# A change to a kernel

A Trainium2 kernel in Tile. Each change is traced through the code before it is run; then its result is given, and at the end why.

## The inputs

From the reference program:

~~~python
kernel_name = 'mk_recurrent_d1_jaxref_r4_987214'
_drawn_inputs = setup_inputs
def setup_inputs(seed: int=0):
    np.random.seed(seed)
    _w = jnp.asarray
    def _L0_attn_setup():
        import jax, jax.numpy as jnp
        import numpy as np
        import math
        FACTOR = 1
        key = jax.random.key(seed)
        x = jax.random.normal(key, (8, 128, 1024), dtype=jnp.float32)
        return {'x': x}
    _L0_attn_in = _L0_attn_setup()
    def _L0_ffn_setup():
        import jax, jax.numpy as jnp
        import numpy as np
        LORA_SCALING = 1.0 / 2.0
        def _qlora_linear(x, wq, A, B):
            w = jnp.tile(wq, (1, 4))
            base = x @ w.T
            lora = x @ A.T @ B.T
            return base + lora * LORA_SCALING
        key = jax.random.key(seed)
        ks = jax.random.split(key, 10)
        d, h, r = (1024, 2752, 2)
        return {'x': jax.random.normal(ks[0], (16, 1, d), dtype=jnp.float32), 'w1q': jax.random.normal(ks[1], (h, d // 4), dtype=jnp.float32) * 0.02, 'a1': jax.random.normal(ks[2], (r, d), dtype=jnp.float32) * 0.02, 'b1': jax.random.normal(ks[3], (h, r), dtype=jnp.float32) * 0.02, 'w3q': jax.random.normal(ks[4], (h, d // 4), dtype=jnp.float32) * 0.02, 'a3': jax.random.normal(ks[5], (r, d), dtype=jnp.float32) * 0.02, 'b3': jax.random.normal(ks[6], (h, r), dtype=jnp.float32) * 0.02, 'w2q': jax.random.normal(ks[7], (d, h // 4), dtype=jnp.float32) * 0.02, 'a2': jax.random.normal(ks[8], (r, h), dtype=jnp.float32) * 0.02, 'b2': jax.random.normal(ks[9], (d, r), dtype=jnp.float32) * 0.02}
    _L0_ffn_in = _L0_ffn_setup()
    _d = {'L0_attn_x': _L0_attn_in['x'], 'L0_ffn_w1q': _L0_ffn_in['w1q'], 'L0_ffn_a1': _L0_ffn_in['a1'], 'L0_ffn_b1': _L0_ffn_in['b1'], 'L0_ffn_w3q': _L0_ffn_in['w3q'], 'L0_ffn_a3': _L0_ffn_in['a3'], 'L0_ffn_b3': _L0_ffn_in['b3'], 'L0_ffn_w2q': _L0_ffn_in['w2q'], 'L0_ffn_a2': _L0_ffn_in['a2'], 'L0_ffn_b2': _L0_ffn_in['b2']}
    _x0 = _d['L0_attn_x']
    _d['L0_attn_x'] = jax.random.normal(jax.random.fold_in(jax.random.key(seed), 1), (2, 2048, 1024), dtype=_x0.dtype)
    del _x0
    return _d
def setup_inputs(seed=0):
    import zlib
    import numpy as np
    out = dict(_drawn_inputs(seed))
    spreads = {}
    factors = {'L0_ffn_a1': 8.0,
     'L0_ffn_b1': 8.0,
     'L0_ffn_a3': 8.0,
     'L0_ffn_b3': 8.0,
     'L0_ffn_a2': 8.0,
     'L0_ffn_b2': 8.0}
    for name, (base, spread) in spreads.items():
        noise = np.random.default_rng([zlib.crc32(name.encode()), seed]).standard_normal(out[name].shape)
        drawn = base * np.exp(spread * noise) if base else spread * noise
        out[name] = jnp.asarray(drawn.astype(out[name].dtype))
    for name, factor in factors.items():
        out[name] = (out[name] * factor).astype(out[name].dtype)
    return out
~~~

## The kernel

This version passes the check below.

~~~python
from contextlib import ExitStack
import concourse.bass as bass
import concourse.tile as tile
from concourse import mybir
from concourse._compat import with_exitstack
from concourse.masks import make_identity
F32 = mybir.dt.float32
U32 = mybir.dt.uint32
I32 = mybir.dt.int32
AF = mybir.ActivationFunctionType
ALU = mybir.AluOpType
L = 1024
H = 2752
Q1 = L // 4
Q2 = H // 4
TOP = 6
EPS = 1e-5
P = 128
RT = 4
NR = RT * P
NC = 6
NL = 129
FULL = 5
REST = Q2 - FULL * P
QF = FULL * P
MID = 2 * FULL
STEPS = MID + 1 + RT
ROLLS = 5
LEAD = 4
@with_exitstack
def block_kernel(ctx: ExitStack, tc: tile.TileContext, x, w13t, w0t, w5t, w2t, a13, b13, b5, a2t, tf, ti, pick, out):
    nc = tc.nc
    rows = x.shape[0]
    macros = rows // NR
    def pool(name, bufs, space=None):
        kw = {} if space is None else {"space": space}
        return ctx.enter_context(tc.tile_pool(name=name, bufs=bufs, **kw))
    const = pool("const", 1)
    p1 = pool("p1", 1)
    p2 = pool("p2", 2)
    p3 = pool("p3", 3)
    p5 = pool("p5", ROLLS)
    small = pool("small", 3)
    keep = pool("keep", 9)
    dram = pool("dram", 9, bass.MemoryType.DRAM)
    ps = pool("ps", 2, bass.MemoryType.PSUM)
    psf = pool("psf", 5, bass.MemoryType.PSUM)
    psu = pool("psu", 1, bass.MemoryType.PSUM)
    def bank(name):
        return ps.tile([P, 512], F32, tag="ps", name=name)
    def full(name):
        return psf.tile([P, 512], F32, tag="psf", name=name)
    ident = const.tile([P, P], F32)
    base = const.tile([P, 1], I32)
    basef = const.tile([P, 1], F32)
    mhalf = const.tile([P, 1], F32)
    tf_sb = const.tile([P, 8, P], F32)
    ti_sb = const.tile([P, 6, NL], F32)
    w13_sb = const.tile([P, FULL, 8, 2, P], F32)
    w5_sb = const.tile([P, 2, 4, P], F32)
    w2_sb = const.tile([P, NC, L], F32)
    b5_sb = const.tile([P, P], F32)
    b13_sb = const.tile([P, FULL, 8], F32)
    a2_sb = const.tile([P, 4 * NC, 2], F32)
    a13_sb = const.tile([P, 8, 32], F32)
    pick_sb = const.tile([P, P], F32)
    minus = const.tile([P, 1], F32)
    b = const.tile([P, 513], F32, name="b")
    def constants():
        nc.gpsimd.memset(mhalf, -0.5)
        nc.gpsimd.memset(minus, -1.0)
        nc.gpsimd.memset(minus[0:1, :], 0.0)
        nc.gpsimd.memset(b[:, 512:513], 0.0)
        make_identity(nc, ident)
        nc.gpsimd.iota(base, pattern=[[0, 1]], base=0, channel_multiplier=2 * L)
    def fold_b(b, bcs):
        at = lambda first, par, n: bass.AP(b.tensor, b.offset + first, [list(b.ap[0]), [par, 2], [n, P]])
        nc.gpsimd.tensor_tensor(bcs[:, 0:2, :], at(0, 1, 2), at(512, -1, -2), ALU.subtract)
        nc.gpsimd.tensor_tensor(bcs[:, 2:4, :], at(2, -1, 2), at(510, 1, -2), ALU.add)
    def lessen(w, w0):
        nc.vector.scalar_tensor_tensor(w(0), w0, minus, w(0), ALU.mult, ALU.add)
        nc.gpsimd.tensor_tensor(w(1), w(1), w0, ALU.subtract)
    def fold_a(a, yc, rest):
        half = lambda lo: a[:, lo : lo + 256].rearrange("p (n o) -> p o n", o=2)
        nc.vector.scalar_tensor_tensor(yc[:, 0:2, :], half(0), rest, half(256), ALU.subtract, ALU.add)
        nc.vector.tensor_tensor(yc[:, 2:4, :], half(0), half(256), ALU.subtract)
    def fold_lora(nat):
        pairs = p1.tile([P, 2, 8, 4], F32, tag="e2", name="a_pairs")
        nc.gpsimd.tensor_tensor(pairs, nat[:, 0], nat[:, 1], ALU.add)
        nc.gpsimd.memset(a13_sb, 0.0)
        whole = p1.tile([P, 8, 4], F32, tag="o2", name="a_whole")
        nc.gpsimd.tensor_tensor(whole[:, :2], pairs[:, 0, :2], pairs[:, 1, :2], ALU.add)
        nc.gpsimd.tensor_tensor(whole[:, 2:], pairs[:, 0, 2:], pairs[:, 1, 2:], ALU.subtract)
        nc.scalar.activation(a13_sb[:, :, :4], whole, AF.Copy, scale=0.125)
    class Corr:
        def __init__(self, m):
            self.m, self.x, self.scratch, self.parts, self.lag, self.w = m, {}, {}, {}, {}, None
        def load(self, r, pool=None, tag="x"):
            row = (self.m * RT + r) * P
            self.x[r] = (pool or p3).tile([P, L], F32, tag=tag, name=f"x_{self.m}_{r}")
            nc.sync.dma_start(self.x[r], x[row : row + P, :])
        def stats(self, r):
            n, xt = f"{self.m}_{r}", self.x[r]
            stats = small.tile([P, 2, 6], F32, tag="stats", name=f"stats_{n}")
            for h in range(2):
                nc.vector.bn_stats(stats[:, h, :], xt[:, h * 512 : (h + 1) * 512])
            mv = small.tile([P, 2], F32, tag="mv", name=f"mv_{n}")
            nc.vector.bn_aggr(mv, stats)
            var = small.tile([P, 1], F32, tag="var", name=f"var_{n}")
            nc.vector.tensor_scalar(var, mv[:, 1:2], EPS, None, ALU.add)
            rstd = small.tile([P, 1], F32, tag="rstd", name=f"rstd_{n}")
            nc.gpsimd.tensor_tensor(rstd, var, mhalf, ALU.pow)
            shift = small.tile([P, 1], F32, tag="shift", name=f"shift_{n}")
            nc.gpsimd.tensor_scalar(shift, mv[:, 0:1], rstd, -1.0, ALU.mult, ALU.mult)
            self.parts[r] = (shift, rstd)
        def norm(self, r, tags=("yc", "bcs")):
            n, xt = f"{self.m}_{r}", self.x[r]
            shift, rstd = self.parts[r]
            rest = small.tile([P, 1], F32, tag="rest", name=f"rest_{n}")
            nc.scalar.activation(xt, xt, AF.Identity, bias=shift, scale=rstd, accum_out=rest)
            nc.gpsimd.tensor_scalar(rest, rest, 1.0 / Q1, None, ALU.mult)
            a = p1.tile([P, 512], F32, tag="a", name=f"a_{n}")
            yc = p1.tile([P, 4, P], F32, tag=tags[0], name=f"yc_{n}")
            bcs = p1.tile([P, 4, P], F32, tag=tags[1], name=f"bcs_{n}")
            nc.vector.tensor_tensor(a, xt[:, :512], xt[:, 512:], ALU.add)
            fold_a(a, yc, rest)
            nc.gpsimd.tensor_tensor(b[:, :512], xt[:, :512], xt[:, 512:], ALU.subtract)
            fold_b(b[:, :], bcs)
            self.parts[r] = (yc, bcs)
        def save(self, r):
            scr = dram.tile([P, 2 * L], F32, tag="scr", name=f"scr_{self.m}_{r}")
            xt = self.x.pop(r)
            nc.sync.dma_start(scr[:, :L], xt)
            nc.sync.dma_start(scr[:, L:], xt)
            self.scratch[r] = scr
        def turn(self, r):
            m = self.m
            if r == 0:
                self.yT = p2.tile([P, 2, NR], F32, tag="yT", name=f"yT_{m}")
                self.cT = p1.tile([P, 2, NR], F32, tag="cT", name=f"cT_{m}")
                self.bT = p1.tile([P, 4, NR], F32, tag="bT", name=f"bT_{m}")
            cols = slice(r * P, (r + 1) * P)
            for i, src in enumerate(self.parts.pop(r)):
                t = bank(f"t{i}_{m}_{r}")
                for k in range(4):
                    nc.tensor.transpose(t[:, k * P : (k + 1) * P], src[:, k, :], ident)
                t3 = t.rearrange("p (k n) -> p k n", k=4)
                if i == 0:
                    nc.scalar.copy(self.yT[:, :, cols], t3[:, 0:2, :])
                    nc.scalar.copy(self.cT[:, :, cols], t3[:, 2:4, :])
                else:
                    nc.scalar.copy(self.bT[:, :, cols], t3)
        def lora_sum(self):
            acc = bank(f"ua_{self.m}")
            src = [self.yT[:, k, :] for k in range(2)] + [self.cT[:, k, :] for k in range(2)]
            src += [self.bT[:, k, :] for k in range(4)]
            for half in range(2):
                for g in range(4):
                    k = 4 * half + g
                    nc.tensor.matmul(
                        acc[32 * g : 32 * g + 32, :], lhsT=a13_sb[:, k, :], rhs=src[k], start=(half == 0), stop=(half == 1)
                    )
            self.some = p1.tile([P, NR], F32, tag="us", name=f"us_{self.m}")
            nc.scalar.copy(self.some, acc)
        def lora_spread(self):
            acc = bank(f"u_{self.m}")
            nc.tensor.matmul(acc, lhsT=pick_sb, rhs=self.some, start=True, stop=True)
            self.u = p1.tile([P, NR], F32, tag="u", name=f"u_{self.m}")
            nc.scalar.copy(self.u, acc)
        def lora_rows(self):
            rows = dram.tile([4, NR], F32, tag="rows", name=f"rows_{self.m}")
            nc.sync.dma_start(rows, self.u[0:4, :])
            self.yU = p1.tile([P, NR], F32, tag="yU", name=f"yU_{self.m}")
            nc.sync.dma_start(self.yU[1:, :], self.yT[1:, 0, :])
            nc.sync.dma_start(self.yU[0:1, :], self.u[2:3, :])
            nc.sync.dma_start(self.yT[0:1, 0, :], self.u[0:1, :])
            self.second = p1.tile([P, 2, NR], F32, tag="second", name=f"second_{self.m}")
            for i in range(2):
                nc.sync.dma_start(
                    self.second[:, i, :], bass.AP(rows.tensor, rows.offset + (2 * i + 1) * NR, [[0, P], [1, NR]])
                )
        def power(self, g, bank=bank):
            m = self.m
            src = (self.yT, self.cT, self.bT[:, 0:2, :], self.bT[:, 2:4, :])[g]
            e, o = bank(f"fe_{m}_{g}"), bank(f"fo_{m}_{g}")
            nc.tensor.matmul(e, lhsT=tf_sb[:, 2 * g, :], rhs=src[:, 0, :], start=True, stop=True)
            nc.tensor.matmul(o, lhsT=tf_sb[:, 2 * g + 1, :], rhs=src[:, 1, :], start=True, stop=True)
            if g == 0:
                self.pwy = p1.tile([P, 2, NR], F32, tag="pwy", name=f"pwy_{m}")
                to = self.pwy
            else:
                to = src
            ec = p1.tile([P, NR], F32, tag="ec", name=f"ec_{m}_{g}")
            e2 = p1.tile([P, NR], F32, tag="e2", name=f"e2_{m}_{g}")
            o2 = p1.tile([P, NR], F32, tag="o2", name=f"o2_{m}_{g}")
            nc.scalar.copy(ec, e)
            nc.scalar.activation(e2, e, AF.Square)
            nc.scalar.activation(o2, o, AF.Square)
            nc.vector.tensor_tensor(to[:, 1, :], ec, o, ALU.mult)
            nc.gpsimd.tensor_tensor(to[:, 0, :], e2, o2, ALU.add)
            if g == 3:
                nc.gpsimd.tensor_tensor(self.bT[:, 0:2, :], self.bT[:, 0:2, :], to, ALU.add)
        def lags(self, r):
            n = f"{self.m}_{r}"
            cols = slice(r * P, (r + 1) * P)
            pw = [t[:, k, cols] for t in (self.pwy, self.cT, self.bT) for k in range(2)]
            even, odd = bank(f"e_{n}"), bank(f"o_{n}")
            for acc, parts in ((odd, (2,)), (even, (0, 1))):
                for par in range(2):
                    for g in parts:
                        k = 2 * g + 1 - par
                        nc.tensor.matmul(
                            acc[:, par * NL : (par + 1) * NL], lhsT=pw[k], rhs=ti_sb[:, k, :],
                            start=(g == parts[0]), stop=(g == parts[-1]),
                        )
            oc = p1.tile([P, 2 * NL], F32, tag="oc", name=f"oc_{n}")
            nc.scalar.copy(oc, odd[:, : 2 * NL])
            corr = p1.tile([P, L], F32, tag="corr", name=f"corr_{n}")
            lag_at = lambda first, par, step, count: bass.AP(
                corr.tensor, corr.offset + first, [list(corr.ap[0]), [par, 2], [step, count]]
            )
            by_par = lambda t, count: t.rearrange("p (o n) -> p o n", o=2)[:, :, :count]
            nc.vector.tensor_tensor(
                lag_at(1, -1, 2, P), by_par(even[:, : 2 * NL], P), by_par(oc, P), ALU.add
            )
            nc.vector.tensor_tensor(
                lag_at(511, 1, -2, P), by_par(even[:, : 2 * NL], P), by_par(oc, P), ALU.subtract
            )
            nc.vector.tensor_tensor(corr[:, 256:257], even[:, 2 * NL - 1 : 2 * NL], oc[:, 2 * NL - 1 : 2 * NL], ALU.add)
            nc.scalar.copy(corr[:, 513:], bass.AP(corr.tensor, corr.offset + 511, [list(corr.ap[0]), [-1, 511]]))
            return corr
        def search(self, r, corr):
            n = f"{self.m}_{r}"
            if r == 0:
                self.top = small.tile([P, RT, 8], F32, tag="top", name=f"top_{self.m}")
            nc.vector.max(self.top[:, r, :], corr)
            where = small.tile([P, 8], U32, tag="where", name=f"where_{n}")
            nc.vector.max_index(where, self.top[:, r, :], corr)
            lag = keep.tile([P, 8], U32, tag="lag", name=f"lag_{n}")
            nc.vector.tensor_scalar(lag, where, float(L - 1), basef, ALU.min, ALU.add)
            self.lag[r] = lag
        def weights(self):
            m, top = self.m, self.top
            e = small.tile([P, RT, TOP], F32, tag="e", name=f"e6_{m}")
            total = small.tile([P, RT], F32, tag="total", name=f"total_{m}")
            first = bass.AP(top.tensor, top.offset, [list(top.ap[0]), [8, RT], [0, TOP]])
            nc.vector.tensor_tensor(e, top[:, :, :TOP], first, ALU.subtract)
            nc.scalar.activation(e, e, AF.Exp)
            nc.vector.reduce_sum(total, e, mybir.AxisListType.X)
            nc.vector.reciprocal(total, total)
            self.w = small.tile([P, RT, TOP], F32, tag="w", name=f"w_{m}")
            each = bass.AP(total.tensor, total.offset, [list(total.ap[0]), [1, RT], [0, TOP]])
            nc.vector.tensor_tensor(self.w, e, each, ALU.mult)
    class Gathers:
        def __init__(self):
            self.ready, self.flying, self.s = [], [], {}
        def add(self, st, r):
            self.ready += [(st, r, k) for k in range(TOP)]
        def begin(self):
            while self.ready and len(self.flying) < LEAD:
                st, r, k = self.ready.pop(0)
                g = p5.tile([P, L], F32, tag="roll", name=f"roll_{st.m}_{r}_{k}")
                nc.gpsimd.indirect_dma_start(
                    out=g, out_offset=None, in_=st.scratch[r].rearrange("p (n o) -> (p n) o", o=1),
                    in_offset=bass.IndirectOffsetOnAxis(ap=st.lag[r][:, k : k + 1], axis=0),
                )
                self.flying.append((st, r, k, g))
        def sum(self, count):
            for _ in range(count):
                if not self.flying:
                    self.begin()
                st, r, k, g = self.flying.pop(0)
                w = st.w[:, r, k : k + 1]
                if k == 0:
                    s = self.s[st.m, r] = p3.tile([P, L], F32, tag="s", name=f"s_{st.m}_{r}")
                    nc.scalar.activation(s, g, AF.Copy, scale=w)
                else:
                    s = self.s[st.m, r]
                    nc.vector.scalar_tensor_tensor(s, g, w, s, ALU.mult, ALU.add)
    class Ffn:
        def __init__(self, m, st):
            self.m, self.st = m, st
            self.zs, self.late, self.accs = {}, [], {}
        def start(self):
            self.zf = [p1.tile([P, NR], F32, tag=f"zf{c}", name=f"zf_{self.m}_{c}") for c in range(NC)]
            self.u2 = psu.tile([P, NR], F32, tag="u2", name=f"u2_{self.m}")
        def seed(self, i, which=(0, 1)):
            if i >= 4 * FULL:
                return
            c, j = divmod(i, 4)
            for wi in which:
                acc = full(f"gu_{self.m}_{c}_{j}_{wi}")
                q = 2 * j + wi
                nc.scalar.activation(acc, self.st.second[:, wi, :], AF.Copy, scale=b13_sb[:, c, q : q + 1])
                self.accs.setdefault(i, []).append(acc)
        def a2(self, c, zs, rows):
            for j, z in enumerate(zs):
                nc.tensor.matmul(
                    self.u2[32 * j : 32 * j + 2, :], lhsT=a2_sb[:rows, 4 * c + j, :], rhs=z[:rows, :],
                    start=(c == 0), stop=(c == FULL),
                )
        def flush(self):
            while self.late:
                self.late.pop(0)()
        def up(self, c, pair, mid, half):
            zs, zf, st = self.zs.setdefault(c, []), self.zf[c], self.st
            for jj in range(2):
                j = 2 * pair + jj
                accs = self.accs.pop(4 * c + j)
                for wi, acc in enumerate(accs):
                    for k in range(2):
                        y = (st.yT[:, 0, :], st.yU)[wi] if k == 0 else st.yT[:, 1, :]
                        nc.tensor.matmul(
                            acc, lhsT=w13_sb[:, c, 2 * j + wi, k, :], rhs=y, start=False, stop=(k == 1),
                            skip_group_check=True,
                        )
                z = p5.tile([P, NR], F32, tag="z", name=f"z_{self.m}_{c}_{j}")
                nc.scalar.activation(z, accs[0], AF.Silu)
                self.seed(4 * c + j + 2)
                nc.vector.tensor_tensor(z, z, accs[1], ALU.mult)
                zs.append(z)
                if j == 1:
                    nc.gpsimd.tensor_tensor(zf, zs[0], zs[1], ALU.add)
                elif j > 1:
                    nc.gpsimd.tensor_tensor(zf, zf, z, ALU.add)
                if jj == 0:
                    self.flush()
                    mid()
                    half()
            if pair == 1:
                self.late.append(lambda: self.a2(c, zs, P))
        def up_rest(self, mid, half):
            accs = []
            for j in range(4):
                acc = full(f"gu_{self.m}_{FULL}_{j}")
                for k in range(2):
                    nc.tensor.matmul(acc, lhsT=w5_sb[:, k, j, :], rhs=self.st.yT[:, k, :], start=(k == 0), stop=False)
                accs.append(acc)
                if j == 1:
                    self.flush()
                    mid()
                    half()
            for j, acc in enumerate(accs):
                at = slice(32 * j, 32 * j + 4)
                nc.tensor.matmul(acc, lhsT=b5_sb[at, :], rhs=self.st.u[at, :], start=False, stop=True)
            zs = self.zs[FULL] = []
            for j, acc in enumerate(accs):
                z = p5.tile([P, NR], F32, tag="z", name=f"z_{self.m}_{FULL}_{j}")
                nc.scalar.activation(z[:64, :], acc[:64, :], AF.Silu)
                nc.vector.tensor_tensor(z[:64, :], z[:64, :], acc[64:, :], ALU.mult)
                zs.append(z)
            self.late.append(lambda: self.a2(FULL, zs, 64))
            last = self.zf[FULL]
            nc.gpsimd.tensor_tensor(last[:64, :], zs[0][:64, :], zs[1][:64, :], ALU.add)
            nc.gpsimd.tensor_tensor(last[:64, :], last[:64, :], zs[2][:64, :], ALU.add)
            nc.vector.tensor_tensor(last[:64, :], last[:64, :], zs[3][:64, :], ALU.add)
        def lora_mid(self):
            self.flush()
            last = self.zf[FULL]
            for j in range(4):
                nc.vector.scalar_tensor_tensor(
                    last[0:2, :], self.u2[32 * j : 32 * j + 2, :], 0.5, last[0:2, :], ALU.mult, ALU.add
                )
            nc.scalar.copy(last[64:, :], last[:64, :])
        def down(self, r, mid, half):
            row = (self.m * RT + r) * P
            xs = []
            for d in range(2):
                xt = p2.tile([P, 512], F32, tag="x2", name=f"x2_{self.m}_{r}_{d}")
                nc.sync.dma_start(xt, x[row : row + P, d * 512 : (d + 1) * 512])
                xs.append(xt)
            accs = [full(f"y_{self.m}_{r}_{d}") for d in range(2)]
            rc = slice(r * P, (r + 1) * P)
            for d, acc in enumerate(accs):
                for c in range(FULL):
                    nc.tensor.matmul(
                        acc, lhsT=self.zf[c][:, rc], rhs=w2_sb[:, c, d * 512 : (d + 1) * 512], start=(c == 0), stop=False
                    )
                if d == 0:
                    if r == 0:
                        self.lora_mid()
                    mid()
                    half()
            for d, acc in enumerate(accs):
                at = slice(64 * d, 64 * d + 64)
                nc.tensor.matmul(
                    acc, lhsT=self.zf[FULL][at, rc], rhs=w2_sb[at, FULL, d * 512 : (d + 1) * 512], start=False, stop=True
                )
            return accs, xs
        def out(self, r, accs, xs, s):
            row = (self.m * RT + r) * P
            last = self.m == macros - 1 and r == RT - 1
            for d in range(2):
                cols = slice(d * 512, (d + 1) * 512)
                g = p2.tile([P, 512], F32, tag="g", name=f"g_{self.m}_{r}_{d}")
                nc.scalar.activation(g, accs[d], AF.Silu)
                nc.vector.tensor_tensor(g, s[:, cols], g, ALU.mult)
                (nc.vector if last else nc.gpsimd).tensor_tensor(g, g, xs[d], ALU.add)
                nc.sync.dma_start(out[row : row + P, cols], g)
    def plan(m, st, nxt, after, gathers, ffn_next):
        pre, mid, half, end = ([[] for _ in range(STEPS)] for _ in range(4))
        first = m == 0
        sums = [(1, 0)] * 7 + [(1, 2)] * 3 + [(1, 1), (0, 0), (2, 1), (2, 1), (0, 0)]
        sums[8] = (2, 2)
        sums[10] = (0, 0)
        sums[9] = (2, 2)
        if first:
            for r in range(RT):
                look(st, r, mid[1 + r], end[1 + r], gathers)
            end[RT].append(st.weights)
            sums = [(0, 0)] * 5 + [(1, 0)] * 2 + [(1, 1)] + [(2, 2)] * 2 + [(2, 1), (2, 1), (2, 1), (2, 1), (0, 0)]
            for c in range(1, FULL):
                if c > 1:
                    pre[c - 2].append(lambda c=c: load_first(c))
                end[c - 1].append(lambda c=c: lessen_part(c))
            pre[FULL - 2].append(lambda: load_first(FULL))
            end[FULL - 1].append(lambda: lessen_part(FULL))
        if nxt is not None:
            if first:
                loads, stats, norms, turns = (1, 2, 4, 5), (3, 4, 5, 6), (4, 5, 6, 7), (6, 7, 8, 9)
                tags = (("yc", "bcs"), ("e2", "o2")) * 2
            else:
                loads, stats, norms, turns = (None, None, 1, 3), (None, 1, 3, 5), (0, 2, 4, 6), (2, 4, 6, 8)
                tags = (("yc", "bcs"),) * RT
            for r in range(RT):
                if loads[r] is not None:
                    pre[loads[r]].append(lambda r=r: nxt.load(r))
                if stats[r] is not None:
                    end[stats[r]].append(lambda r=r: nxt.stats(r))
                end[norms[r]].append(lambda r=r: (nxt.norm(r, tags[r]), nxt.save(r)))
                pre[turns[r]].append(lambda r=r: nxt.turn(r))
            mid[8 + first].append(nxt.lora_sum)
            (mid[9] if first else pre[9]).append(lambda: nxt.power(0))
            (pre[10] if first else mid[9]).append(lambda: nxt.power(1))
            (mid[10] if first else pre[10]).append(lambda: nxt.power(2))
            (pre[11] if first else mid[10]).append(lambda: nxt.power(3))
            (mid[11] if first else pre[11]).extend([nxt.lora_spread, nxt.lora_rows])
            if first:
                ats, thens = (mid[12], pre[13], mid[13], mid[14]), (end[12], mid[13], end[13], end[14])
            else:
                ats, thens = mid[MID + 1 :], end[MID + 1 :]
            for r in range(RT):
                look(nxt, r, ats[r], thens[r], gathers)
            end[STEPS - 1].append(nxt.weights)
            mid[STEPS - 1].append(lambda: (ffn_next.seed(0), ffn_next.seed(1, (0,))))
            end[STEPS - 1].insert(0, lambda: ffn_next.seed(1, (1,)))
        if after is not None:
            pre[MID + 2].append(lambda: after.load(0))
            pre[MID + 4].append(lambda: after.load(1))
            end[MID + 4].append(lambda: after.stats(0))
        return pre, mid, half, end, sums
    def look(st, r, at, then, gathers):
        box = []
        at.append(lambda: box.append(st.lags(r)))
        then.append(lambda: (st.search(r, box.pop()), gathers.add(st, r)))
    first_times = {}
    def load_first(c):
        w0 = first_times[c] = p3.tile([P, 8, P], F32, tag="s", name=f"w0_{c}")
        if c < FULL:
            nc.sync.dma_start(w0, bass.AP(w0t.tensor, w0t.offset + c * 8 * P, [[0, P], [P, 8], [1, P]]))
        else:
            nc.sync.dma_start(w0[:, :4, :], bass.AP(w0t.tensor, w0t.offset + c * 8 * P, [[0, P], [P, 4], [1, P]]))
    def lessen_part(c):
        w0 = first_times.pop(c)
        if c < FULL:
            lessen(lambda k: w13_sb[:, c, :, k, :], w0)
        else:
            lessen(lambda k: w5_sb[:, k, :, :], w0[:, :4, :])
    with tc.manual_schedule():
        corrs = [Corr(m) for m in range(macros)] + [None, None]
        ffns = [Ffn(m, corrs[m]) for m in range(macros)] + [None]
        gathers = Gathers()
        st = corrs[0]
        st.load(0)
        nat = p1.tile([P, 2, 2, 8, 4], F32, tag="pwy", name="a_nat")
        nc.sync.dma_start(nat, a13)
        st.load(1)
        st.load(2)
        st.load(3, p3, "s")
        nc.sync.dma_start(pick_sb, pick)
        nc.sync.dma_start(tf_sb, tf)
        nc.sync.dma_start(w13_sb[:, 0], w13t[:, 0])
        load_first(0)
        nc.sync.dma_start(b13_sb, b13)
        nc.sync.dma_start(w13_sb[:, 1], w13t[:, 1])
        load_first(1)
        nc.sync.dma_start(ti_sb, ti)
        nc.sync.dma_start(a2_sb, a2t)
        nc.sync.dma_start(b5_sb, b5)
        constants()
        st.stats(0)
        st.stats(1)
        st.norm(0)
        st.stats(2)
        st.norm(1, ("zf0", "zf1"))
        st.turn(0)
        st.stats(3)
        fold_lora(nat)
        st.norm(2, ("zf2", "zf3"))
        st.turn(1)
        st.norm(3, ("zf4", "zf5"))
        st.turn(2)
        st.turn(3)
        nc.vector.tensor_copy(basef, base)
        lessen_part(0)
        st.lora_sum()
        st.power(0, full)
        st.lora_spread()
        st.lora_rows()
        for g in range(1, 4):
            st.power(g, full)
        for r in range(RT):
            st.save(r)
        for c in range(2, FULL):
            nc.sync.dma_start(w13_sb[:, c], w13t[:, c])
        nc.sync.dma_start(w5_sb, w5t)
        nc.sync.dma_start(w2_sb, w2t)
        ffns[0].seed(0)
        ffns[0].seed(1)
        for m in range(macros):
            ffn = ffns[m]
            ffn.start()
            pre, mid, half, end, sums = plan(m, corrs[m], corrs[m + 1], corrs[m + 2], gathers, ffns[m + 1])
            for p in range(STEPS):
                for f in pre[p]:
                    f()
                gathers.begin()
                middle = lambda p=p: [f() for f in mid[p]]
                def others(p=p):
                    gathers.sum(sums[p][0])
                    for f in half[p]:
                        f()
                if p < MID:
                    ffn.up(p // 2, p % 2, middle, others)
                elif p == MID:
                    ffn.up_rest(middle, others)
                else:
                    r = p - MID - 1
                    accs, xs = ffn.down(r, middle, others)
                    ffn.out(r, accs, xs, gathers.s.pop((m, r)))
                gathers.sum(sums[p][1])
                for f in end[p]:
                    f()
def _tables():
    import numpy as np
    def wave(f, t):
        return np.exp(-2j * np.pi * (np.outer(t, f) % L) / L)
    n, j, k = np.arange(P), np.arange(64), np.arange(65)
    blocks = []
    for par in range(2):
        w = wave(4 * k, 2 * n + par)
        real = w.real.copy()
        if par:
            real[:, 64] = w.imag[:, 64]
        blocks.append(np.concatenate([real, w.imag[:, 1:64]], 1))
    for par in range(2):
        w = wave(4 * j + 2, 2 * n + par)
        blocks.append(np.concatenate([w.real, w.imag], 1))
    odd = 2 * n + 1
    blocks += [wave(odd, 2 * n + par).real for par in range(2)]
    last = wave(odd, 2 * n + 2).imag
    last[-1] *= 0.5
    blocks += [last, wave(odd, 2 * n + 1).imag]
    weight = np.full(65, 4.0)
    weight[[0, 64]] = 2.0
    fy, wy = np.concatenate([4 * k, 4 * k[1:64]]), np.concatenate([weight, weight[1:64]])
    dy = np.where(fy == 256, 0.0, np.where(fy == 0, 4.0, 8.0))
    fc = np.tile(4 * j + 2, 2)
    back = []
    for f, even, cross in ((fy, wy, dy), (fc, 4.0, 8.0), (odd, 4.0, 8.0)):
        for lags, scale in ((2 * np.arange(NL), even), (2 * np.arange(NL) + 1, cross)):
            back.append((scale / L * wave(f, lags).real).T)
    return np.stack(blocks, 1).astype(np.float32), np.ascontiguousarray(np.stack(back, 1).astype(np.float32))
def kernel(**inputs):
    import numpy as np
    import concourse.bacc as bacc
    from concourse.bass_utils import run_bass_kernel_spmd
    f32 = np.float32
    v = {k[3:] if k == "L0_attn_x" else k[7:]: np.asarray(a) for k, a in inputs.items()}
    xin = np.ascontiguousarray(inputs["L0_attn_x"])
    w13 = np.stack([v[k].reshape(4, Q2, P, 2)[:, :QF].reshape(4, FULL, P, P, 2) for k in ("w1q", "w3q")])
    w13 = np.ascontiguousarray(w13.transpose(4, 2, 1, 0, 5, 3)).reshape(P, FULL, 8, 2, P)
    w0 = np.zeros((FULL + 1, 8, P), f32)
    w0[:FULL] = w13[0, :, :, 0]
    b = np.stack([v[k].reshape(4, Q2, 2)[:, :QF].reshape(4, FULL, P, 2) for k in ("b1", "b3")])
    b = b.transpose(4, 2, 1, 0, 3).reshape(2, FULL, 8, P)
    w13[0, :, :, 0] = b[0]
    b13 = np.ascontiguousarray(b[1].transpose(2, 0, 1))
    w5 = np.zeros((P, 2, 4, P), f32)
    for name, to in (("w1q", 2), ("w3q", 66)):
        w5[..., to : to + REST] = v[name].reshape(4, Q2, P, 2)[:, QF:].transpose(2, 3, 0, 1)
    w0[FULL, :4] = w5[0, 0]
    w5[0, 0] = 0
    w2t = np.zeros((P, NC, L), f32)
    w2t[:, :FULL] = v["w2q"].T[:QF].reshape(FULL, P, L).transpose(1, 0, 2)
    for to in (0, 64):
        w2t[to : to + 2, FULL] = v["b2"].T
        w2t[to + 2 : to + 2 + REST, FULL] = v["w2q"].T[QF:]
    a13 = np.zeros((P, 4, 8, 4), f32)
    both = np.concatenate([v["a1"], v["a3"]]).T
    n = np.arange(P)
    for par in range(2):
        k, at = 2 * n + par, (2 * n + 2, 2 * n + 1)[par]
        for part in (par, 2 + par):
            for i, t in enumerate((k, k + 256, k + 512, k + 768)):
                a13[:, 2 * (i % 2) + i // 2, part] = both[t]
        for i, t in enumerate((k, k + 512, -k, 512 - k)):
            a13[:, 2 * (i % 2) + i // 2, 4 + par] = both[t % L]
        for i, t in enumerate((at, at + 512, 512 - at, -at)):
            a13[:, 2 * (i % 2) + i // 2, 6 + par] = both[t % L]
    a13[-1, [1, 3], 6] = 0
    a13 = a13.reshape(P, 2, 2, 8, 4).transpose(0, 2, 1, 3, 4).copy()
    pick = np.zeros((P, P), f32)
    b5 = np.zeros((P, P), f32)
    a2t = np.zeros((P, 4 * NC, 2), f32)
    b1, b3 = (v[k].T.reshape(2, 4, Q2) for k in ("b1", "b3"))
    for i in range(4):
        at = 32 * i
        for g in range(4):
            pick[32 * g + np.arange(4), 32 * i + np.arange(4)] = 1.0
        b5[at : at + 2, 2 : 2 + REST] = b1[:, i, QF:]
        b5[at + 2 : at + 4, 66 : 66 + REST] = b3[:, i, QF:]
    a2 = v["a2"].T.reshape(4, Q2, 2)
    for j in range(4):
        for c in range(FULL):
            a2t[:, 4 * c + j] = a2[j, c * P : (c + 1) * P]
        a2t[2 : 2 + REST, 4 * FULL + j] = a2[j, QF:]
    tf, ti = _tables()
    arrays = {
        "x": xin.reshape(-1, L), "w13t": w13, "w0t": w0, "w5t": w5, "w2t": w2t,
        "a13": a13, "b13": b13, "b5": b5, "a2t": a2t, "tf": tf, "ti": ti, "pick": pick,
    }
    nc = bacc.Bacc("TRN2", target_bir_lowering=False, num_devices=1)
    args = [nc.dram_tensor(f"in_{k}", a.shape, F32, kind="ExternalInput").ap() for k, a in arrays.items()]
    args.append(nc.dram_tensor("out_0", arrays["x"].shape, F32, kind="ExternalOutput").ap())
    with tile.TileContext(nc) as tc:
        block_kernel(tc, *args)
    r = run_bass_kernel_spmd(nc, [{f"in_{k}": a for k, a in arrays.items()}], core_ids=[0])
    return r.results[0]["out_0"].reshape(xin.shape)
~~~

## The check

Each version is built for the chip and then run in the instruction-level simulator with its race detector on. The run must end, and the outputs must be finite and agree with the reference within bounds. A version can fail by a data race, a semaphore race, a deadlock, NaN or inf, wrong values, a read of memory that it has not written, or a refusal by the build. The simulator fills memory that was never written with NaN and refuses most reads of bytes that still belong to an earlier tile. Tile gives a tile its slot at its first write; tiles of one tag take their slots in the order in which the code first writes them, while other ready work may be reordered; a deadlock over slots is found when the kernel is built.

## Change 1, to the kernel above

~~~diff
--- before.py
+++ after.py
@@ -167,19 +167,105 @@
             nc.tensor.matmul(acc, lhsT=pick_sb, rhs=self.some, start=True, stop=True)
             self.u = p1.tile([P, NR], F32, tag="u", name=f"u_{self.m}")
             nc.scalar.copy(self.u, acc)
-        def lora_rows(self):
             rows = dram.tile([4, NR], F32, tag="rows", name=f"rows_{self.m}")
             nc.sync.dma_start(rows, self.u[0:4, :])
-            self.yU = p1.tile([P, NR], F32, tag="yU", name=f"yU_{self.m}")
-            nc.sync.dma_start(self.yU[1:, :], self.yT[1:, 0, :])
-            nc.sync.dma_start(self.yU[0:1, :], self.u[2:3, :])
-            nc.sync.dma_start(self.yT[0:1, 0, :], self.u[0:1, :])
             self.second = p1.tile([P, 2, NR], F32, tag="second", name=f"second_{self.m}")
             for i in range(2):
                 nc.sync.dma_start(
                     self.second[:, i, :], bass.AP(rows.tensor, rows.offset + (2 * i + 1) * NR, [[0, P], [1, NR]])
                 )
-        def power(self, g, bank=bank):
+            nc.scalar.copy(self.yT[0:1, 0, :], acc[0:1, :])
+            nc.scalar.copy(self.yU[0:1, :], acc[32:33, :])
+        def again(self):
+            self.yU = p1.tile([P, NR], F32, tag="yU", name=f"yU_{self.m}")
+            nc.scalar.copy(self.yU, self.yT[:, 0, :])
+        def norm_first(self, r, b, yc):
+            xt = self.x[r]
+            shift, rstd = self.parts[r]
+            rest = small.tile([P, 1], F32, tag="rest", name=f"rest_{self.m}_{r}")
+            nc.scalar.activation(xt, xt, AF.Identity, bias=shift, scale=rstd, accum_out=rest)
+            nc.gpsimd.tensor_scalar(rest, rest, 1.0 / Q1, None, ALU.mult)
+            a = p1.tile([P, 512], F32, tag="a", name=f"a_{self.m}_{r}")
+            nc.vector.tensor_tensor(b[:, :512], xt[:, :512], xt[:, 512:], ALU.subtract)
+            nc.vector.tensor_tensor(a, xt[:, :512], xt[:, 512:], ALU.add)
+            fold_a(a, yc, rest)
+            self.parts[r] = (b, yc)
+        def back_first(self, r, back):
+            b = self.parts[r][0]
+            nc.scalar.copy(back, bass.AP(b.tensor, b.offset + 512, [list(b.ap[0]), [-1, 257]]))
+            self.parts[r] += (back,)
+        def turn_first(self, r, signs):
+            m = self.m
+            if r == 0:
+                self.yT = p2.tile([P, 2, NR], F32, tag="yT", name=f"yT_{m}")
+                self.cT = p1.tile([P, 2, NR], F32, tag="cT", name=f"cT_{m}")
+                self.bT = p1.tile([P, 4, NR], F32, tag="bT", name=f"bT_{m}")
+                self.some = p1.tile([P, NR], F32, tag="us", name=f"us_{m}")
+            cols = slice(r * P, (r + 1) * P)
+            b, yc, back = self.parts.pop(r)
+            t = full(f"t1_{m}_{r}")
+            for k, (at, sign) in enumerate(((0, 1), (1, 1), (2, 0), (1, 0))):
+                for h, (src, e) in enumerate(((b, ident), (back, signs[sign]))):
+                    times = bass.AP(src.tensor, src.offset + at, [list(src.ap[0]), [2, P]])
+                    nc.tensor.matmul(t[:, k * P : (k + 1) * P], lhsT=times, rhs=e, start=(h == 0), stop=(h == 1))
+            nc.scalar.copy(self.bT[:, :, cols], t.rearrange("p (k n) -> p k n", k=4))
+            t = full(f"t0_{m}_{r}")
+            for k in range(4):
+                nc.tensor.transpose(t[:, k * P : (k + 1) * P], yc[:, k, :], ident)
+            t3 = t.rearrange("p (k n) -> p k n", k=4)
+            nc.scalar.copy(self.yT[:, :, cols], t3[:, 0:2, :])
+            nc.scalar.copy(self.cT[:, :, cols], t3[:, 2:4, :])
+        def lora_sum_first(self, r, count):
+            cols = slice(r * P, (r + count) * P)
+            acc = bank(f"ua_{self.m}_{r}")
+            src = [self.yT[:, k, cols] for k in range(2)] + [self.cT[:, k, cols] for k in range(2)]
+            src += [self.bT[:, k, cols] for k in range(4)]
+            for half in range(2):
+                for g in range(4):
+                    k = 4 * half + g
+                    nc.tensor.matmul(
+                        acc[32 * g : 32 * g + 32, : count * P], lhsT=a13_sb[:, k, :], rhs=src[k],
+                        start=(half == 0), stop=(half == 1),
+                    )
+            nc.scalar.copy(self.some[:, cols], acc[:, : count * P])
+        def lora_first(self, ffn):
+            m = self.m
+            self.yU = p1.tile([P, NR], F32, tag="yU", name=f"yU_{m}")
+            nc.gpsimd.tensor_copy(self.yU, self.yT[:, 0, :])
+            self.second = p1.tile([P, 2, NR], F32, tag="second", name=f"second_{m}")
+            self.u = p1.tile([P, NR], F32, tag="u", name=f"u_{m}")
+            self.pwy = p1.tile([P, 2, NR], F32, tag="pwy", name=f"pwy_{m}")
+            ec = p1.tile([P, NR], F32, tag="ec", name=f"ec_{m}_0")
+            e2 = p1.tile([P, NR], F32, tag="e2", name=f"e2_{m}_0")
+            o2 = p1.tile([P, NR], F32, tag="o2", name=f"o2_{m}_0")
+            def on_all(i):
+                acc = full(f"second_{m}_{i}")
+                col = pick_sb[:, 2 * i + 1 : 2 * i + 2]
+                every = bass.AP(col.tensor, col.offset, [list(col.ap[0]), [0, P]])
+                nc.tensor.matmul(acc, lhsT=every, rhs=self.some, start=True, stop=True)
+                return acc
+            e = full(f"fe_{m}_0")
+            nc.tensor.matmul(e, lhsT=tf_sb[:, 0, :], rhs=self.yT[:, 0, :], start=True, stop=True)
+            nc.scalar.copy(ec, e)
+            nc.scalar.activation(e2, e, AF.Square)
+            gate = on_all(0)
+            nc.vector.tensor_copy(self.second[:, 0, :], gate)
+            ffn.seed(0, (0,))
+            acc = full(f"u_{m}")
+            nc.tensor.matmul(acc, lhsT=pick_sb, rhs=self.some, start=True, stop=True)
+            nc.vector.tensor_copy(self.yT[0:1, 0, :], acc[0:1, :])
+            nc.vector.tensor_copy(self.yU[0:1, :], acc[32:33, :])
+            nc.vector.tensor_copy(self.u, acc)
+            o = full(f"fo_{m}_0")
+            nc.tensor.matmul(o, lhsT=tf_sb[:, 1, :], rhs=self.yT[:, 1, :], start=True, stop=True)
+            nc.vector.tensor_tensor(self.pwy[:, 1, :], ec, o, ALU.mult)
+            up = on_all(1)
+            nc.scalar.copy(self.second[:, 1, :], up)
+            ffn.seed(0, (1,))
+            nc.scalar.activation(o2, o, AF.Square)
+            nc.gpsimd.tensor_tensor(self.pwy[:, 0, :], e2, o2, ALU.add)
+            ffn.seed(1)
+        def power(self, g):
             m = self.m
             src = (self.yT, self.cT, self.bT[:, 0:2, :], self.bT[:, 2:4, :])[g]
             e, o = bank(f"fe_{m}_{g}"), bank(f"fo_{m}_{g}")
@@ -282,8 +368,11 @@
             self.m, self.st = m, st
             self.zs, self.late, self.accs = {}, [], {}
         def start(self):
-            self.zf = [p1.tile([P, NR], F32, tag=f"zf{c}", name=f"zf_{self.m}_{c}") for c in range(NC)]
+            self.zf = {}
             self.u2 = psu.tile([P, NR], F32, tag="u2", name=f"u2_{self.m}")
+        def sum_of(self, c):
+            self.zf[c] = p1.tile([P, NR], F32, tag=f"zf{c}", name=f"zf_{self.m}_{c}")
+            return self.zf[c]
         def seed(self, i, which=(0, 1)):
             if i >= 4 * FULL:
                 return
@@ -303,7 +392,7 @@
             while self.late:
                 self.late.pop(0)()
         def up(self, c, pair, mid, half):
-            zs, zf, st = self.zs.setdefault(c, []), self.zf[c], self.st
+            zs, st = self.zs.setdefault(c, []), self.st
             for jj in range(2):
                 j = 2 * pair + jj
                 accs = self.accs.pop(4 * c + j)
@@ -320,9 +409,9 @@
                 nc.vector.tensor_tensor(z, z, accs[1], ALU.mult)
                 zs.append(z)
                 if j == 1:
-                    nc.gpsimd.tensor_tensor(zf, zs[0], zs[1], ALU.add)
+                    nc.gpsimd.tensor_tensor(self.sum_of(c), zs[0], zs[1], ALU.add)
                 elif j > 1:
-                    nc.gpsimd.tensor_tensor(zf, zf, z, ALU.add)
+                    nc.gpsimd.tensor_tensor(self.zf[c], self.zf[c], z, ALU.add)
                 if jj == 0:
                     self.flush()
                     mid()
@@ -350,7 +439,7 @@
                 nc.vector.tensor_tensor(z[:64, :], z[:64, :], acc[64:, :], ALU.mult)
                 zs.append(z)
             self.late.append(lambda: self.a2(FULL, zs, 64))
-            last = self.zf[FULL]
+            last = self.sum_of(FULL)
             nc.gpsimd.tensor_tensor(last[:64, :], zs[0][:64, :], zs[1][:64, :], ALU.add)
             nc.gpsimd.tensor_tensor(last[:64, :], last[:64, :], zs[2][:64, :], ALU.add)
             nc.vector.tensor_tensor(last[:64, :], last[:64, :], zs[3][:64, :], ALU.add)
@@ -405,22 +494,23 @@
         sums[10] = (0, 0)
         sums[9] = (2, 2)
         if first:
+            sums = [(0, 0)] * 6 + [(1, 0), (1, 1)] + [(2, 1)] * 6 + [(3, 0)]
+            mid[0].append(lambda: st.power(1))
+            pre[1].append(lambda: st.power(2))
+            mid[1].append(lambda: st.power(3))
             for r in range(RT):
-                look(st, r, mid[1 + r], end[1 + r], gathers)
-            end[RT].append(st.weights)
-            sums = [(0, 0)] * 5 + [(1, 0)] * 2 + [(1, 1)] + [(2, 2)] * 2 + [(2, 1), (2, 1), (2, 1), (2, 1), (0, 0)]
-            for c in range(1, FULL):
-                if c > 1:
-                    pre[c - 2].append(lambda c=c: load_first(c))
-                end[c - 1].append(lambda c=c: lessen_part(c))
-            pre[FULL - 2].append(lambda: load_first(FULL))
-            end[FULL - 1].append(lambda: lessen_part(FULL))
+                look(st, r, mid[2 + r], end[2 + r], gathers)
+            end[1 + RT].append(st.weights)
+            for c in range(2, FULL + 1):
+                pre[(0, 1, 3, 5)[c - 2]].append(lambda c=c: load_first(c))
+            for c in range(1, FULL + 1):
+                end[2 * c - 2].append(lambda c=c: lessen_part(c))
         if nxt is not None:
             if first:
-                loads, stats, norms, turns = (1, 2, 4, 5), (3, 4, 5, 6), (4, 5, 6, 7), (6, 7, 8, 9)
-                tags = (("yc", "bcs"), ("e2", "o2")) * 2
+                loads, stats, norms, turns = (None, None, None, 3), (0, 1, 3, 5), (0, 1, 5, 6), (pre[6], mid[6], pre[7], pre[8])
+                tags = (("yc", "bcs"), ("zf4", "zf5"), ("e2", "o2"), ("yc", "bcs"))
             else:
-                loads, stats, norms, turns = (None, None, 1, 3), (None, 1, 3, 5), (0, 2, 4, 6), (2, 4, 6, 8)
+                loads, stats, norms, turns = (None, None, 1, 3), (None, 1, 3, 5), (0, 2, 4, 6), (pre[2], pre[4], pre[6], pre[8])
                 tags = (("yc", "bcs"),) * RT
             for r in range(RT):
                 if loads[r] is not None:
@@ -428,19 +518,15 @@
                 if stats[r] is not None:
                     end[stats[r]].append(lambda r=r: nxt.stats(r))
                 end[norms[r]].append(lambda r=r: (nxt.norm(r, tags[r]), nxt.save(r)))
-                pre[turns[r]].append(lambda r=r: nxt.turn(r))
-            mid[8 + first].append(nxt.lora_sum)
-            (mid[9] if first else pre[9]).append(lambda: nxt.power(0))
-            (pre[10] if first else mid[9]).append(lambda: nxt.power(1))
-            (mid[10] if first else pre[10]).append(lambda: nxt.power(2))
-            (pre[11] if first else mid[10]).append(lambda: nxt.power(3))
-            (mid[11] if first else pre[11]).extend([nxt.lora_spread, nxt.lora_rows])
-            if first:
-                ats, thens = (mid[12], pre[13], mid[13], mid[14]), (end[12], mid[13], end[13], end[14])
-            else:
-                ats, thens = mid[MID + 1 :], end[MID + 1 :]
+                turns[r].append(lambda r=r: nxt.turn(r))
+            mid[8].append(nxt.lora_sum)
+            pre[9].append(lambda: nxt.power(0))
+            mid[9].append(lambda: nxt.power(1))
+            pre[10].extend([lambda: nxt.power(2), nxt.again])
+            mid[10].append(lambda: nxt.power(3))
+            pre[11].append(nxt.lora_spread)
             for r in range(RT):
-                look(nxt, r, ats[r], thens[r], gathers)
+                look(nxt, r, mid[MID + 1 + r], end[MID + 1 + r], gathers)
             end[STEPS - 1].append(nxt.weights)
             mid[STEPS - 1].append(lambda: (ffn_next.seed(0), ffn_next.seed(1, (0,))))
             end[STEPS - 1].insert(0, lambda: ffn_next.seed(1, (1,)))
@@ -470,11 +556,11 @@
         corrs = [Corr(m) for m in range(macros)] + [None, None]
         ffns = [Ffn(m, corrs[m]) for m in range(macros)] + [None]
         gathers = Gathers()
-        st = corrs[0]
+        st, then = corrs[:2]
         st.load(0)
+        st.load(1)
         nat = p1.tile([P, 2, 2, 8, 4], F32, tag="pwy", name="a_nat")
         nc.sync.dma_start(nat, a13)
-        st.load(1)
         st.load(2)
         st.load(3, p3, "s")
         nc.sync.dma_start(pick_sb, pick)
@@ -487,36 +573,44 @@
         nc.sync.dma_start(ti_sb, ti)
         nc.sync.dma_start(a2_sb, a2t)
         nc.sync.dma_start(b5_sb, b5)
+        wide = p1.tile([P, L], F32, tag="corr", name="b_other")
+        negative = p1.tile([P, P], F32, tag="zf1", name="negative")
         constants()
+        nc.gpsimd.memset(wide[:, 512:513], 0.0)
+        nc.gpsimd.tensor_scalar(negative, ident, -1.0, None, ALU.mult)
+        fold_lora(nat)
+        bs = (b[:, :], wide[:, :])
+        ycs = [p1.tile([P, 4, P], F32, tag=tag, name=f"yc_{tag}") for tag in ("yc", "zf0")]
+        backs = [p1.tile([P, 257], F32, tag=tag, name=f"back_{tag}") for tag in ("bcs", "zf2")]
+        norm = lambda r: (st.norm_first(r, bs[r % 2], ycs[r % 2]), st.save(r))
         st.stats(0)
         st.stats(1)
-        st.norm(0)
+        norm(0)
+        st.back_first(0, backs[0][:, :])
         st.stats(2)
-        st.norm(1, ("zf0", "zf1"))
-        st.turn(0)
-        st.stats(3)
-        fold_lora(nat)
-        st.norm(2, ("zf2", "zf3"))
-        st.turn(1)
-        st.norm(3, ("zf4", "zf5"))
-        st.turn(2)
-        st.turn(3)
+        norm(1)
+        for r in range(RT):
+            st.turn_first(r, (ident, negative))
+            if r + 1 < RT:
+                st.back_first(r + 1, backs[(r + 1) % 2][:, :])
+            if r + 3 < RT:
+                st.stats(r + 3)
+            if r + 2 < RT:
+                norm(r + 2)
+            if r == 2:
+                st.lora_sum_first(0, 3)
+        st.lora_sum_first(3, 1)
         nc.vector.tensor_copy(basef, base)
         lessen_part(0)
-        st.lora_sum()
-        st.power(0, full)
-        st.lora_spread()
-        st.lora_rows()
-        for g in range(1, 4):
-            st.power(g, full)
-        for r in range(RT):
-            st.save(r)
-        for c in range(2, FULL):
+        then.load(0)
+        then.load(1)
+        nc.sync.dma_start(w13_sb[:, 2], w13t[:, 2])
+        then.load(2)
+        for c in range(3, FULL):
             nc.sync.dma_start(w13_sb[:, c], w13t[:, c])
         nc.sync.dma_start(w5_sb, w5t)
         nc.sync.dma_start(w2_sb, w2t)
-        ffns[0].seed(0)
-        ffns[0].seed(1)
+        st.lora_first(ffns[0])
         for m in range(macros):
             ffn = ffns[m]
             ffn.start()
@@ -615,11 +709,11 @@
     a2t = np.zeros((P, 4 * NC, 2), f32)
     b1, b3 = (v[k].T.reshape(2, 4, Q2) for k in ("b1", "b3"))
     for i in range(4):
-        at = 32 * i
+        at, own = 32 * i, 2 * (i == 1)
         for g in range(4):
-            pick[32 * g + np.arange(4), 32 * i + np.arange(4)] = 1.0
-        b5[at : at + 2, 2 : 2 + REST] = b1[:, i, QF:]
-        b5[at + 2 : at + 4, 66 : 66 + REST] = b3[:, i, QF:]
+            pick[32 * g + np.arange(4), at + (np.arange(4) ^ own)] = 1.0
+        b5[at + own : at + own + 2, 2 : 2 + REST] = b1[:, i, QF:]
+        b5[at + 2 - own : at + 4 - own, 66 : 66 + REST] = b3[:, i, QF:]
     a2 = v["a2"].T.reshape(4, Q2, 2)
     for j in range(4):
         for c in range(FULL):
~~~

### Trace

1. Hunks in order.
 - `lora_rows` is merged into `lora_spread`. Rows 0 of `yT` and `yU` now come from PSUM `acc[0:1]` and `acc[32:33]`; `again` copies `yT` to `yU`.
 - New first-block functions: `norm_first`, `back_first`, `turn_first` (psf banks through `full`), `lora_sum_first` (ps), `lora_first` (psf, with seeds between). `power` uses only `bank`.
 - `zf` tiles are made lazily by `sum_of`.
 - `plan` for m=0 gets new sums, power, look, load_first, norm and turn positions, with tags zf4, zf5, e2, o2.
 - Setup: `wide` (tag corr), `negative` (zf1), `ycs`, `backs`, and early `then.load(0..2)`.
 - Host: `pick` and `b5` permute group 1.

2. Host permutation. For i=1, `own`=2, so `pick[32*g+k, 32+(k^2)] = 1`, and output row 32 is u row 2, which `yU[0:1]` wants. Rows 32..35 are u2,u3,u0,u1. `b5[34:36]` holds b1 and `b5[32:34]` holds b3, matching `self.u[at]` in `up_rest`. Rows 0..3 stay unpermuted, so `(2*i+1)*NR` still names u1 and u3, as do columns 1 and 3 in `on_all`. Correct.

3. Does the matmul form of the fold equal `fold_b`? `back[i] = b[512-i]`, i=0..256. k=0 gives b[2n]-b[512-2n]; k=1 gives b[1+2n]-b[511-2n]; k=2 gives b[2+2n]+b[510-2n]; k=3 gives b[1+2n]+b[511-2n]. These are the four `fold_b` planes. The largest index is 2+254=256, inside 257. Element 512 is zeroed in `b` by `constants` and in `wide` by its memset. `negative` is written after `make_identity`. Values agree.

4. Setup order. Trips: turn 0, back 1, stats 3, norm 2; turn 1, back 2, norm 3; turn 2, back 3, sum of columns 0..383; turn 3, then sum of 384..511. `parts[r]` has three members at each pop, and `some` is complete before `lora_first`. Each `xt` is saved in `norm` before its slot is wanted by `then.load`. No missing writer.

5. m=0 slots. Tag s: x_0_3, w0_0, w0_1 fill three slots. Loads 2..5 come at p=0,1,3,5 and the lessens at the ends of 0,2,4,6,8, so at p=6 w0_4, w0_5 and s_0_0 make three. Sum totals: p6 1, p7 3, p8 6, p9 9, p10 12, p11 15, p12 18, p13 21, p14 24. s_0_1 begins at p9, after w0_5 is done; `out(3)` follows the third sum of p14, the 24th. At p11 s_0_0, s_0_1 and s_0_2 are live, which is three. `weights` at end[5] precedes the first sum at p6. No cycle.

6. Norms for block 1: end[0], end[1], end[5], end[6]; turns pre[6], mid[6], pre[7], pre[8]. The yc/bcs pair of r=0 is read at pre[6], before r=3 writes at end[6]. zf4 and zf5 are read at mid[6]; `sum_of(4)` first writes at p=8 and `sum_of(5)` at p=10. cT/bT of block 0 are last read by lags at mid[5], before pre[6]. This order of first writes and last reads is what makes this legal. Closed.

7. Steady `lora_spread`. `again` runs at pre[10], when the old `yU` has had its last read at p=9. `self.u` of block m is read at p=10; the new one is written at pre[11]. `power(0)` at pre[9] reads the clean row 0. The engine copies take operands from partitions 0 and 32, both in ScalarE's reach for PSUM. Closed.

8. Seeds and written-bits. `seed` writes PSUM by `nc.scalar.activation(acc, ...)`, then `up` adds with `start=False`. Do the bits under the seed hold? The Trainium skill's PSUM page states that ScalarE writes neither set nor clear the bits, and that a matmul without first_mm overwrites where the bit is clear. The seed therefore survives only if the bank's previous TensorE user left all 512 columns set.

9. Previously the psf tiles before the seeds were the eight e/o tiles of `power(g, full)`, each one start=True matmul over 512 columns: all bits set. The turns used `bank`, which is never seeded.

10. Now `turn_first` takes psf tiles. In t1 each k issues `start=(h == 0)` on 128 columns of one bank. The page says first_mm clears bits for the whole 2 KiB bank in the quadrants written. After k=3 only columns 384..511 are set. The data survives, as each group is finished. The t0 tiles are four fp32 transposes in one bank; the page describes packing four with flags 0x1, which would leave the same state. The transpose's flag is not printed here.

11. Which bank does the first seed get? psf has five slots. If freed slots are taken in order of release, the tiles run t1_0:0, t0_0:1, t1_1:2, t0_1:3, t1_2:4, t0_2:0, t1_3:1, t0_3:2, then `fe` 3, the first `on_all` 4, and `gu_0_0_0` 0. Slot 0 was last written by t0_2, with bits clear in columns 0..383. Next: u 1, fo 2, up 3, gu_0_0_1 4, gu_0_1_0 1, gu_0_1_1 2; the last three seeded banks had full 512-column writes just before.

12. Consequence for `gu_0_0_0`: the first `up` matmul, k=0, overwrites columns 0..383 and sets their bits; k=1 adds. The seed `second[:,0,:]*b13` is lost for 384 rows in 128 hidden units. That term is the second LoRA rank of the gate, with factors of 8 on a1 and b1, so it is comparable to the base product. The output stays finite but wrong in the first block.

13. Could another choice of slot save it? With the lowest free slot always taken, `gu_0_0_0` would likely follow `fe` or the first `on_all`, with all bits set. The allocator's rule is not printed, so this remains possible.

14. Other PSUM uses: later psf tiles (`up`, `up_rest`, `down`) write all 512 columns, so seeds from block 1 on are safe. `lora_sum_first` uses ps with start per quadrant, which is sound.

15. Forecast: scheduling, slots, permutation and folds close. The weak place is the `gu_0_0_0` seed in a bank left by the four-part starts of `turn_first`. With slots reused in rotation this gives finite, wrong values; a different slot rule would let the version pass.

Verdict before the run: it gives wrong values (chance of passing: 40 in 100).

### Result

The version passed the check.

## Why change 1 passed

A near version deadlocked:

~~~text
DeadlockException: Deadlock detected!
Tile yU_1_940 (needed by I-941, InstTensorCopy from kernel.py::181) is waiting for a slot of tag 'yU' of pool 'p1' (bufs=1); all of that tag's slots are held by yU_0_349.
Tile fo_1_0_972 (needed by I-974, InstMatmult from kernel.py::273) is waiting for a slot of tag 'ps' of pool 'ps' (bufs=2); all of that tag's slots are held by fe_1_0_971, ua_1_942.
If the tiles on a line above must be live at the same time, raise bufs= for their tag or give some of them another tag.
  line 730, in kernel: with tile.TileContext(nc) as tc:
~~~

From that version to this one:

~~~diff
--- before.py
+++ after.py
@@ -520,8 +520,8 @@
                 end[norms[r]].append(lambda r=r: (nxt.norm(r, tags[r]), nxt.save(r)))
                 turns[r].append(lambda r=r: nxt.turn(r))
-            mid[8].extend([nxt.again, nxt.lora_sum])
+            mid[8].append(nxt.lora_sum)
             pre[9].append(lambda: nxt.power(0))
             mid[9].append(lambda: nxt.power(1))
-            pre[10].append(lambda: nxt.power(2))
+            pre[10].extend([lambda: nxt.power(2), nxt.again])
             mid[10].append(lambda: nxt.power(3))
             pre[11].append(nxt.lora_spread)
~~~

For every block after the first, the change moves the first write of `yU` into `again`. Tag `yU` is in `p1`, one slot, so `yU_1` can be first written only after the last read of `yU_0`. Those reads are in `up`, `y = (st.yT[:, 0, :], st.yU)[wi]`, for p=0 to 9. `up_rest` at p=10 reads no `yU`. The line that keeps it right is `pre[10].extend([lambda: nxt.power(2), nxt.again])`.

The near version had `mid[8].extend([nxt.again, nxt.lora_sum])`. There the copy stands on ScalarE amid p=8, before the `up` matmuls of its second half and of p=9. The message shows that copy waiting for `yU_0_349`. Behind it on ScalarE stands `lora_sum`'s `nc.scalar.copy(self.some, acc)`, so `ua_1_942` stays held. `fe_1_0_971` holds the other `ps` slot, and `fo_1_0_972` cannot start. In code order the `fo` matmul of pre[9] stands before the `up` matmuls of p=9 on TensorE, so the remaining `yU_0` reads are never reached: a cycle.

The rule of one slot and `bufs=1` comes from the code and message. At pre[11] `lora_spread` then overwrites row 0, after `power(0)` at pre[9] read it clean. The passing run settles nothing about the chip.

The trace in hindsight. Step 7 closed the deciding place: "`again` runs at pre[10], when the old `yU` has had its last read at p=9". The error is in the forecast of step 15. Step 11 assumed "freed slots are taken in order of release", a builder rule that is not printed, and step 12 turned it into a lost seed. Step 13 admitted the gap, yet step 15 still forecast on it. Step 10 likewise left the transposes' flag open, though slot 0 in step 11's count was last written by the transposes of `t0_2`. Step 11 also broke its own rule by putting `gu_0_1_1` in slot 2: on ScalarE the last read of `up` (slot 3) stands before that of `fo` (slot 2). This slip changes nothing, as both were written over all 512 columns.

What the code did show is that `lora_first` runs `fe` and `on_all(0)`, both 512 columns wide, before `ffn.seed(0, (0,))`, and the others before the later seeds. If recently freed slots are taken first, every seed in `lora_first` follows a full write. Which slot rule or bit state applied is not printed, so whether the seed survived is not pinned by the run.

To carry over. When a write of a one-slot tile is moved to an earlier or later step, find the last read of the previous tile of that tag and check that the new first write stands after it in the code, so that nothing the last read waits for is queued behind that write on an in-order engine. A fault that needs an unprinted slot order should not outweigh steps that close.
